# Two-deep pipelining of the radix-rank passes of the edge sort between the Vector and Tensor engines

A Trainium2 kernel in raw Bass, reviewed for correctness before it was run.

## The reference

~~~python
import numpy as np
import jax
import jax.numpy as jnp
def _softmax(x, axis=-1):
    return jax.nn.softmax(x, axis=axis)
def _gelu(x):
    return jax.nn.gelu(x, approximate=True)
def _silu(x):
    return jax.nn.silu(x)
def _sigmoid(x):
    return jax.nn.sigmoid(x)
def _layernorm(x, axis=-1, eps=1e-05):
    m = jnp.mean(x, axis=axis, keepdims=True)
    v = jnp.var(x, axis=axis, keepdims=True)
    return (x - m) / jnp.sqrt(v + eps)
def _scatter_add(tgt, idx, src, axis=0):
    return tgt.at[idx].add(src)
def _segment_sum(src, seg, n):
    return jax.ops.segment_sum(src, seg, n)
kernel_name = 'mk_gnn_ffn_d1_gnn_r64_51fdfd'
def setup_inputs(seed: int=0):
    np.random.seed(seed)
    _w = jnp.asarray
    def _rec_inputs():
        import jax
        import jax.numpy as jnp
        _gk = jax.random.key(seed)
        x = -0.0003713 + 1 * jax.random.normal(jax.random.fold_in(_gk, 1), (50000, 256), jnp.float32)
        _s = jax.random.randint(jax.random.fold_in(_gk, 2), (6250,), 0, 50000, jnp.int32)
        _d = jax.random.randint(jax.random.fold_in(_gk, 3), (6250,), 0, 50000, jnp.int32)
        _loop = jnp.arange(50000, dtype=jnp.int32)
        src = jnp.concatenate([_s, _d, _loop])
        dst = jnp.concatenate([_d, _s, _loop])
        _o = jnp.argsort(dst, stable=True)
        src = src[_o]
        dst = dst[_o]
        return (x, src, dst)
    x, src, dst = _rec_inputs()
    def _L0_gnn_setup():
        import jax, jax.numpy as jnp
        import numpy as np
        N = 50000
        E = 12500
        HIDDEN = 256
        HEADS = 8
        HEAD_DIM = HIDDEN // HEADS
        def _linear_params(key, fan_in, fan_out):
            k1, k2 = jax.random.split(key)
            s = 1.0 / np.sqrt(fan_in)
            W = jax.random.uniform(k1, (fan_in, fan_out), jnp.float32, -s, s)
            b = jax.random.uniform(k2, (fan_out,), jnp.float32, -s, s)
            return (W, b)
        key = jax.random.key(seed)
        ks = jax.random.split(key, 7)
        h = jax.random.normal(ks[0], (N, HIDDEN), jnp.float32)
        row = jnp.sort(jax.random.randint(ks[1], (E,), 0, N))
        col = jax.random.randint(ks[2], (E,), 0, N)
        Wq, bq = _linear_params(ks[3], HIDDEN, HIDDEN)
        Wk, bk = _linear_params(ks[4], HIDDEN, HIDDEN)
        Wv, bv = _linear_params(ks[5], HIDDEN, HIDDEN)
        Wo, bo = _linear_params(ks[6], HIDDEN, HIDDEN)
        return dict(h=h, row=row, col=col, Wq=Wq, bq=bq, Wk=Wk, bk=bk, Wv=Wv, bv=bv, Wo=Wo, bo=bo)
    _L0_gnn_all = _L0_gnn_setup()
    _L0_gnn_in = {k: v for k, v in _L0_gnn_all.items() if k in ('Wq', 'bq', 'Wk', 'bk', 'Wv', 'bv', 'Wo', 'bo')}
    del _L0_gnn_all
    def _L0_ffn_setup():
        import jax, jax.numpy as jnp
        import numpy as np
        B, S, D = (8, 64, 256)
        H = 4 * D
        CAPACITY = 0.5
        key = jax.random.key(seed)
        ks = jax.random.split(key, 6)
        x = jax.random.normal(ks[0], (B, S, D), dtype=jnp.float32)
        attention_mask = jnp.zeros((B, 1, 1, S), dtype=jnp.float32)
        wr = jax.random.normal(ks[1], (D, 1), dtype=jnp.float32) * 0.02
        br = jnp.zeros((1,), dtype=jnp.float32)
        w1 = jax.random.normal(ks[2], (D, H), dtype=jnp.float32) * 0.02
        b1 = jnp.zeros((H,), dtype=jnp.float32)
        w2 = jax.random.normal(ks[3], (H, D), dtype=jnp.float32) * 0.02
        b2 = jnp.zeros((D,), dtype=jnp.float32)
        return {'x': x, 'attention_mask': attention_mask, 'wr': wr, 'br': br, 'w1': w1, 'b1': b1, 'w2': w2, 'b2': b2}
    _L0_ffn_all = _L0_ffn_setup()
    _L0_ffn_in = {k: v for k, v in _L0_ffn_all.items() if k in ('attention_mask', 'wr', 'br', 'w1', 'b1', 'w2', 'b2')}
    del _L0_ffn_all
    return {'x': x, 'src': src, 'dst': dst, 'L0_gnn_Wq': _L0_gnn_in['Wq'], 'L0_gnn_bq': _L0_gnn_in['bq'], 'L0_gnn_Wk': _L0_gnn_in['Wk'], 'L0_gnn_bk': _L0_gnn_in['bk'], 'L0_gnn_Wv': _L0_gnn_in['Wv'], 'L0_gnn_bv': _L0_gnn_in['bv'], 'L0_gnn_Wo': _L0_gnn_in['Wo'], 'L0_gnn_bo': _L0_gnn_in['bo'], 'L0_ffn_attention_mask': _L0_ffn_in['attention_mask'], 'L0_ffn_wr': _L0_ffn_in['wr'], 'L0_ffn_br': _L0_ffn_in['br'], 'L0_ffn_w1': _L0_ffn_in['w1'], 'L0_ffn_b1': _L0_ffn_in['b1'], 'L0_ffn_w2': _L0_ffn_in['w2'], 'L0_ffn_b2': _L0_ffn_in['b2']}
def reference(x, src, dst, L0_gnn_Wq, L0_gnn_bq, L0_gnn_Wk, L0_gnn_bk, L0_gnn_Wv, L0_gnn_bv, L0_gnn_Wo, L0_gnn_bo, L0_ffn_attention_mask, L0_ffn_wr, L0_ffn_br, L0_ffn_w1, L0_ffn_b1, L0_ffn_w2, L0_ffn_b2):
    import jax
    import jax.numpy as jnp
    def _L0_gnn_ref(h, row, col, Wq, bq, Wk, bk, Wv, bv, Wo, bo):
        import jax, jax.numpy as jnp
        import numpy as np
        N = 50000
        E = 12500
        HIDDEN = 256
        HEADS = 8
        HEAD_DIM = HIDDEN // HEADS
        def _linear_params(key, fan_in, fan_out):
            k1, k2 = jax.random.split(key)
            s = 1.0 / np.sqrt(fan_in)
            W = jax.random.uniform(k1, (fan_in, fan_out), jnp.float32, -s, s)
            b = jax.random.uniform(k2, (fan_out,), jnp.float32, -s, s)
            return (W, b)
        n = h.shape[0]
        scaling = HEAD_DIM ** (-0.5)
        q = (h @ Wq + bq).reshape(n, HEADS, HEAD_DIM) * scaling
        k = (h @ Wk + bk).reshape(n, HEADS, HEAD_DIM)
        v = (h @ Wv + bv).reshape(n, HEADS, HEAD_DIM)
        s = jnp.einsum('ehd,ehd->eh', q[row], k[col])
        m = jax.ops.segment_max(s, row, num_segments=n)
        p = jnp.exp(s - m[row])
        denom = jax.ops.segment_sum(p, row, num_segments=n)
        attn = p / denom[row]
        out = jax.ops.segment_sum(attn[:, :, None] * v[col], row, num_segments=n)
        return out.reshape(n, HIDDEN) @ Wo + bo
    def _L0_ffn_ref(x, attention_mask, wr, br, w1, b1, w2, b2):
        import jax, jax.numpy as jnp
        import numpy as np
        B, S, D = (8, 64, 256)
        H = 4 * D
        CAPACITY = 0.5
        b, s, d = x.shape
        weights = (jnp.einsum('bsd,do->bso', x, wr) + br)[..., 0]
        k = max(1, int(CAPACITY * s))
        kk = k - 1 if k > 1 else 1
        _, idx = jax.lax.top_k(weights, k)
        sel_idx = idx[:, :kk]
        sel = jnp.take_along_axis(x, sel_idx[:, :, None], axis=1)
        h = jax.nn.gelu(jnp.einsum('bkd,dh->bkh', sel, w1) + b1)
        y = jnp.einsum('bkh,hd->bkd', h, w2) + b2
        w_sel = jnp.take_along_axis(weights, sel_idx, axis=1)
        y = y * w_sel[..., None]
        batch_idx = jnp.arange(b)[:, None]
        processed = jnp.zeros_like(x).at[batch_idx, sel_idx].set(y)
        return processed + x
    x = x + _L0_gnn_ref(_layernorm(x, axis=-1), src, dst, L0_gnn_Wq, L0_gnn_bq, L0_gnn_Wk, L0_gnn_bk, L0_gnn_Wv, L0_gnn_bv, L0_gnn_Wo, L0_gnn_bo)
    x = x + _L0_ffn_ref(_layernorm(x, axis=-1)[None], L0_ffn_attention_mask, L0_ffn_wr, L0_ffn_br, L0_ffn_w1, L0_ffn_b1, L0_ffn_w2, L0_ffn_b2)[0]
    return x
_drawn_inputs = setup_inputs
def setup_inputs(seed=0):
    import zlib
    import numpy as np
    out = dict(_drawn_inputs(seed))
    spreads = {'L0_ffn_b1': (0.0, 0.8), 'L0_ffn_b2': (0.0, 0.741)}
    factors = {'L0_gnn_bq': 30.901,
     'L0_gnn_bk': 64.0,
     'L0_gnn_bv': 3.037,
     'L0_ffn_wr': 3.944,
     'L0_ffn_w1': 4.655,
     'L0_ffn_w2': 4.342}
    for name, (base, spread) in spreads.items():
        noise = np.random.default_rng([zlib.crc32(name.encode()), seed]).standard_normal(out[name].shape)
        drawn = base * np.exp(spread * noise) if base else spread * noise
        out[name] = jnp.asarray(drawn.astype(out[name].dtype))
    for name, factor in factors.items():
        out[name] = (out[name] * factor).astype(out[name].dtype)
    return out
~~~

## The kernel before

This version passed the check below.

Parts that the change does not touch are left out, as marked.

~~~python
import concourse.bass as bass
from concourse import mybir
from concourse.alu_op_type import AluOpType as ALU
from contextlib import ExitStack
f32 = mybir.dt.float32
bf16 = mybir.dt.bfloat16
i32 = mybir.dt.int32
i16 = mybir.dt.int16
f16 = mybir.dt.float16
u16 = mybir.dt.uint16
ACT = mybir.ActivationFunctionType
AX = mybir.AxisListType.X
IDX = bass.IndirectOffsetOnAxis
ds = bass.ds
P = 128
D = 256
HEADS = 8
HD = D // HEADS
HID = 4 * D
EPS = 1e-5
BIG = 1e30
NONE = 65535
FAR = 70000.0
WS = 32.0
def gnn_ffn_kernel(nc, x, src, dst, Wq, bq, Wk, bk, Wv, bv, Wo, bo, wr, br, w1, b1, w2, b2, out):
    N = x.shape[0]
    E = src.shape[0]
    T = N // P
    REST = N - P * T
    G = 3
    NGRP = T // G
    assert T % (2 * G) == 0 and 0 < REST and REST % 16 == 0
    TC = T + G
    LO = 512
    HI = (N + LO - 1) // LO
    EP = 125
    EC = E // EP
    assert E == EP * EC and EC % 20 == 0
    JC = (-(-E // P) + 7) // 8 * 8
    JB = JC // 4
    assert JB <= P and JC <= 512
    LBASE = P
    LLEN = JC * P + 2 * P
    KK = max(1, N // 2) - 1
    FG = 4
    NFG = -(-KK // (FG * P))
    FC = NFG * FG
    KT = D // P
    HT = HID // P
    SCALE = HD ** -0.5
    qkv_t = nc.dram_tensor("qkv_t", [N, 3 * D], f32, kind="Internal").ap()
    attn_t = nc.dram_tensor("attn_t", [N, D], f32, kind="Internal").ap()
    cnt_t = nc.dram_tensor("cnt_t", [HI * LO, 1], f32, kind="Internal").ap()
    seen_t = nc.dram_tensor("seen_t", [HI * LO, 1], f32, kind="Internal").ap()
    lists = [nc.dram_tensor(f"list_{k}", [LLEN, 2], i32, kind="Internal").ap() for k in range(2)]
    reset_t = nc.dram_tensor("reset_t", [JC, P], f32, kind="Internal").ap()
    norm_t = nc.dram_tensor("norm_t", [N, 4], f32, kind="Internal").ap()
    def grouped(table, w):
        return table[0:P * T, :].rearrange("(p t) c -> p t c", t=T)
    with ExitStack() as ctx:
        def sb(name, shape, dt=f32):
            return ctx.enter_context(nc.sbuf_tensor(name, shape, dt))
        def sem(name):
            return ctx.enter_context(nc.semaphore(name))
        def pair(name):
            return [sem(f"{name}{u}") for u in range(2)]
        wqkv = sb("wqkv", [P, 2, KT, 3 * D], f16)
        wo = sb("wo", [P, KT, D])
        w1s = sb("w1s", [P, 2, KT, HID], f16)
        w2s = sb("w2s", [P, 2, HT, D], f16)
        bqkv = sb("bqkv", [P, 3 * D])
        bos = sb("bos", [P, D])
        b2s = sb("b2s", [P, D])
        b1s = sb("b1s", [P, HT])
        wrs = sb("wrs", [P, D])
        brs = sb("brs", [P, 1])
        ident = sb("ident", [P, P])
        iota = sb("iota", [P, LO], i16)
        digits = sb("digits", [P, 16])
        bits = sb("bits", [P, 16])
        from_here = sb("from_here", [P, P], bf16)
        ones_b = sb("ones_b", [P, P], bf16)
        zeros_b = sb("zeros_b", [P, LO], bf16)
        before = sb("before", [P, P])
        ones = sb("ones", [P, P])
        zeros = sb("zeros", [P, LO])
        eps = sb("eps", [P, 1])
        opened = sb("opened", [16, 16, 16])
        node = sb("node", [P, TC], i32)
        SPACE = 18432
        space = sb("space", [P, SPACE])
        taken = {"early": 0, "late": 0}
        def in_space(when, shape, dt=f32, each=1):
            width = 1
            for n in shape[1:]:
                width *= n
            a = taken[when]
            taken[when] += (width + each - 1) // each
            assert taken[when] <= SPACE
            v = space[0:shape[0], a:taken[when]]
            if dt != f32:
                v = v.bitcast(dt)[:, 0:width]
            names = "abc"[0:len(shape) - 1]
            if len(names) > 1:
                sizes = {n: c for n, c in zip(names, shape[1:])}
                v = v.rearrange(f"p ({' '.join(names)}) -> p {' '.join(names)}", **sizes)
            return v
        def early(*shape, dt=f32, each=1):
            return in_space("early", shape, dt, each)
        def late(*shape, dt=f32, each=1):
            return in_space("late", shape, dt, each)
        bank = [ctx.enter_context(nc.psum_tensor(f"qkv_ps{k}", [P, 1024], f32)) for k in range(2)]
        bank2 = [ctx.enter_context(nc.psum_tensor(f"ps{k}", [P, 512], f32)) for k in range(4)]
        qkv_ps = bank
        tp_ps = bank2[0:2]
        sort_ps = bank2[2:4]
        b_tp_ps = bank2[0:3]
        half = [bank[0][:, 0:512], bank[0][:, 512:1024], bank[1][:, 0:512], bank[1][:, 512:1024]]
        none = early(P, LLEN * 2 // P, dt=i32)
        edge = early(EP, 2, EC, dt=i32)
        edge_f = early(EP, 2, EC)
        is_self = early(EP, EC)
        lo_i = early(EP, EC, dt=i32)
        hi_i = early(EP, EC, dt=i32)
        lo_f = early(EP, EC)
        hi_f = early(EP, EC)
        oh_hi = early(EP, 4, P, dt=bf16, each=2)
        oh_lo = early(EP, 4, LO, dt=bf16, each=2)
        cnt_s = early(HI, LO)
        W = max(EC, JC)
        digit_i = early(P, W, dt=i32)
        digit = early(P, W)
        onehot = early(P, W, dt=bf16, each=2)
        upto = early(P, W)
        place = early(P, W)
        pos = early(P, W)
        pos_i = early(P, W, dt=i32)
        base = sb("base", [P, 1])
        pay = early(P, W, 2, dt=i32)
        row_i = early(P, JC, dt=i32)
        idx_blk = sb("idx_blk", [P, 2, 10], i32)
        pay_blk = sb("pay_blk", [P, 2, 10, 2], i32)
        groups_f = sb("groups_f", [P, 1])
        groups_i = sb("groups_i", [P, 1], i32)
        lst = early(JB, 4, 2 * P, dt=i32)
        lst_f = early(JB, 2, 4, P)
        near = early(JB, 2, 4, 2 * P, dt=i32)
        near_f = early(JB, 2, 4, P)
        reset_s = early(JB, 4, P)
        rows_in = sb("rows_in", [P, 4, G, D])
        xg, ag = rows_in[:, 0:2, :, :], rows_in[:, 2:4, :, :]
        stats = sb("stats", [P, 2, G, 6])
        mv = sb("mv", [P, 2, G, 2])
        sd = sb("sd", [P, 2, G])
        rs = sb("rs", [P, 2, G])
        h = sb("h", [P, 2, G, D])
        ht = sb("ht", [P, 2, G, D])
        ht2 = ht[:, :, :, :].rearrange("p u g d -> p (u g d)").bitcast(f16)\
            .rearrange("p (u s g d) -> p u s g d", u=2, s=2, g=G)
        qkv = sb("qkv", [P, 2, G, 3 * D])
# ... lines 161 to 235 left out
        node_f = late(P, 2, T + 1)
        oh_slot = late(P, 4, 2, P, dt=bf16, each=2)
        oh_col = late(P, 4, FC, dt=bf16, each=2)
        past = late(P, FC)
        chosen = late(P, FC, dt=i32)
# ... lines 241 to 247 left out
        fzt = ends[:, :, :].rearrange("p a c -> p (a c)")[:, 0:2 * KT * FG * P].bitcast(f16)\
            .rearrange("p (u s k n) -> p u s k n", u=2, s=2, k=KT)
        up_ps = [*half[0:2], *[b[:, :] for b in sort_ps]]
        fy = late(P, 2, D)
        consts = sem("consts")
# ... lines 253 to 263 left out
        cnt_stored = sem("cnt_stored")
        sort_oh = sem("sort_oh")
        sort_mm = sem("sort_mm")
        pos_ready = sem("pos_ready")
        groups_ready = sem("groups_ready")
# ... lines 269 to 347 left out
        def _(sp):
# ... lines 349 to 359 left out
            for l in lists:
                sp.dma_start(l.rearrange("(p c) k -> p (c k)", p=P), none[:, :]).then_inc(prefilled, 16)
            sp.dma_start(seen_t.rearrange("(p c) k -> p (c k)", p=HI), zeros[0:HI, :]).then_inc(prefilled, 16)
            def load_x(g, u, tail=False):
                if tail:
                    sp.dma_start(xg[0:REST, u, 0, :], x[P * T:N, :]).then_inc(ax_in[u], 16)
                else:
                    sp.dma_start(xg[:, u, :, :],
                                 grouped(x, D)[:, ds(g * G, G), :]).then_inc(ax_in[u], 16)
            def store_qkv(g, u, tail=False):
                if tail:
                    sp.dma_start(qkv_t[P * T:N, :], qkv[0:REST, u, 0, :]).then_inc(a_stored[u], 16)
                    sp.dma_start(attn_t[P * T:N, :], qkv[0:REST, u, 0, 2 * D:]).then_inc(a_stored[u], 16)
                else:
                    sp.dma_start(grouped(qkv_t, 3 * D)[:, ds(g * G, G), :], qkv[:, u, :, :])\
                      .then_inc(a_stored[u], 16)
                    sp.dma_start(grouped(attn_t, D)[:, ds(g * G, G), :], qkv[:, u, :, 2 * D:])\
                      .then_inc(a_stored[u], 16)
            def a_group(i, u, tail_next=False, load=True):
                g = 2 * i + u
                if load:
# ... lines 381 to 384 left out
            def a_loop(lo, hi):
                with sp.Fori(lo, hi) as i:
                    for u in range(2):
                        a_group(i, u)
# ... lines 389 to 406 left out
            a_group(NGRP // 2 - 2, 0)
            a_group(NGRP // 2 - 2, 1, tail_next=True)
            for u in range(2):
                a_group(NGRP // 2 - 1, u, load=False)
            sp.wait_ge(a_ev, 3 * NGRP + 3)
            store_qkv(NGRP, 0, tail=True)
            load_list(1, 4)
            for k, o in enumerate((-1, 1)):
# ... lines 415 to 423 left out
            def load_rows(c, u, reset_row):
                sp.wait_ge(e_run, c + 1)
                sp.dma_start(row_bc[:, u, :, :].rearrange("p e k -> p (e k)"),
                             rows_of[ds(c + 1, 1), :].partition_broadcast(P)).then_inc(e_row_in[u], 16)
                sp.dma_start(reset_bc[:, u, :],
                             reset_t[ds(reset_row, 1), :].partition_broadcast(HEADS))\
                  .then_inc(e_row_in[u], 16)
            with sp.Fori(0, groups * 4) as i:
                for u in range(2):
                    load_rows(i * 2 + u, u, i * 2 + u)
# ... lines 434 to 439 left out
            def load_b(g, u, tail=False, first=False):
# ... lines 441 to 444 left out
                else:
                    sp.dma_start(ag[:, u, :, :], grouped(attn_t, D)[:, ds(g * G, G), :]).then_inc(b_in[u], 16)
                if not first:
                    sp.wait_ge(b_xb, g - 1)
                if tail:
                    sp.dma_start(xg[0:REST, u, 0, :], x[P * T:N, :]).then_inc(b_xin[u], 16)
                else:
                    sp.dma_start(xg[:, u, :, :], grouped(x, D)[:, ds(g * G, G), :]).then_inc(b_xin[u], 16)
            for u in range(2):
                load_b(u, u, first=True)
            with sp.Fori(0, NGRP // 2 - 1) as i:
                for u in range(2):
                    load_b(i * 2 + (u + 2), u)
            load_b(NGRP, 0, tail=True)
            sp.wait_ge(norm_ready, 1)
            sp.dma_start(grouped(norm_t, 4), norm_s[:, 0:T, :]).then_inc(norm_stored, 16)
            sp.dma_start(norm_t[P * T:N, :], norm_s[0:REST, T, :]).then_inc(norm_stored, 16)
        @block.gpsimd
        def _(pool):
            for k, s in enumerate((*sum(scat, []), *e_sc, *f_sc)):
                pool.dma_start(opened[:, 4 + k, :], x[0:16, 0:16]).then_inc(s, 16)
            table_end = pool.to_reg(N - 1)
            list_end = pool.to_reg(LLEN - 1)
            def alone():
                pool.sem_inc(aside, 1)
            pool.iota(iota[:, :], [[1, LO]], base=0, channel_multiplier=0)
            pool.memset(ones_b[:, :], 1.0)
            pool.memset(zeros_b[:, :], 0.0)
            pool.memset(zeros[:, :], 0.0)
            pool.memset(ones[:, :], 1.0)
            pool.memset(eps[:, :], EPS)
            pool.memset(none[:, :], NONE)
            pool.memset(ident[:, :], 0.0)
            pool.memset(from_here[:, :], -1.0)
            pool.memset(before[:, :], 1.0)
            pool.iota(digits[:, :], [[1, 16]], base=0, channel_multiplier=0,
                      allow_small_or_imprecise_dtypes=True)
            for k in range(16):
                pool.memset(bits[:, k:k + 1], float(1 << (15 - k)))
            pool.iota(node[:, 0:T], [[1, T]], base=0, channel_multiplier=T)
            pool.iota(node[:, T:TC], [[0, G]], base=P * T, channel_multiplier=1)
            pool.drain()
            pool.affine_select(out=ident[:, :], in_=ident[:, :], compare_op=ALU.not_equal, fill=1.0,
                               base=0, pattern=[[-1, P]], channel_multiplier=1)
            pool.affine_select(out=from_here[:, :], in_=from_here[:, :], compare_op=ALU.is_ge, fill=0.0,
                               base=0, pattern=[[-1, P]], channel_multiplier=1)
            pool.affine_select(out=before[:, :], in_=before[:, :], compare_op=ALU.is_gt, fill=0.0,
                               base=0, pattern=[[1, P]], channel_multiplier=-1)
            for t in (ends, rows_in, cntg, fn, cnt_n, seen_n):
                pool.memset(t[:], 0.0)
            pool.iota(pcol[:, :], [[0, 1]], base=0, channel_multiplier=1,
                      allow_small_or_imprecise_dtypes=True)
            pool.affine_select(out=live[:, :], in_=ones[:, 0:1], compare_op=ALU.is_gt, fill=0.0,
                               base=REST, pattern=[[0, 1]], channel_multiplier=-1)
            pool.drain().then_inc(consts, 1)
            pool.wait_ge(prefilled, 48)
            pool.wait_ge(pos_ready, 1)
            def scatter_block(k, u, start, width, n, count, target):
                pool.wait_ge(scat[k][u], count + 16)
                pool.tensor_copy(idx_blk[0:n, u, 0:width], pos_i[0:n, ds(start, width)])
                pool.tensor_copy(pay_blk[0:n, u, 0:width, :], pay[0:n, ds(start, width), :])
                pool.drain()
                for c in range(width):
                    pool.indirect_dma_start(target, IDX(ap=idx_blk[0:n, u, c:c + 1], axis=0),
                                            pay_blk[0:n, u, c, :], None,
                                            bounds_check=list_end, oob_is_err=False)\
                        .then_inc(scat[k][u], 16)
            with pool.Fori(0, EC // 20) as i:
                for u in range(2):
                    scatter_block(0, u, i * 20 + u * 10, 10, EP, i * 160, lists[0])
# ... lines 515 to 519 left out
            for k in range(1, 4):
                pool.wait_ge(pos_ready, k + 1)
                with pool.Fori(0, groups) as i:
                    for u in range(2):
                        scatter_block(k, u, i * 8 + u * 4, 4, P, i * 64, lists[k % 2])
# ... lines 525 to 527 left out
            def index(j, u):
                pool.tensor_copy(gidx[:, u, :], idx_all[:, ds(j, 1), :].rearrange("p a k -> p (a k)"))\
                    .then_inc(e_idx, 1)
            def gather(u):
# ... lines 532 to 538 left out
            for u in range(2):
# ... lines 540 to 543 left out
                gather(u)
            with pool.Fori(0, groups * 4) as i:
                for u in range(2):
                    c = i * 2 + u
                    pool.wait_ge(e_used, c + 1)
                    pool.wait_ge(e_sc[u], i * 32 + 16)
                    pool.tensor_copy(sidx[:, u, :], idx_all[:, ds(c, 1), 2])
                    index(c + 2, u)
                    pool.wait_ge(e_idx, c + 3)
# ... lines 553 to 571 left out
            pool.wait_ge(late_in, 96)
            with pool.Fori(0, NGRP // 2) as i:
                for u in range(2):
                    b_group(i, u)
            b_group(NGRP // 2, 0)
            def f_gather(g, i, u):
                pool.wait_ge(f_sc[u], i * (FG * 16) + 16)
                alone()
                pool.tensor_copy(fidx[:, u, :], chosen[:, ds(g * FG, FG)])
                pool.drain()
                for c in range(FG):
# ... lines 583 to 598 left out
            f_gather(0, 0, 0)
            with pool.Fori(0, (NFG - 1) // 2) as i:
                f_gather(i * 2 + 1, i, 1)
                f_scatter(i * 2, 0)
# ... lines 603 to 613 left out
        def _(act):
            act.dma_start(wo[:, :, :], Wo.rearrange("(k p) n -> p k n", p=P)).then_inc(late_in, 16)
            act.dma_start(b1s[:, :], b1.rearrange("(k p) -> p k", p=P),
                          allow_slow_non_contiguous=True).then_inc(late_in, 16)
            act.dma_start(brs[:, :], br.rearrange("(a n) -> a n", a=1).partition_broadcast(P))\
                .then_inc(late_in, 16)
# ... lines 620 to 634 left out
            def a_dev(g, u):
                act.wait_ge(a_var, g + 1)
                act.activation(sd[:, u, :], mv[:, u, :, 1], ACT.Sqrt, bias=eps[:, 0:1]).then_inc(a_sd, 1)
            def a_group(g, u, ahead=True):
                a_high(g + 1, 1 - u, 0)
                if ahead:
# ... lines 641 to 645 left out
            for k in range(G):
                a_high(0, 0, k)
            with act.Fori(0, NGRP // 2 - 1) as i:
                for u in range(2):
                    a_group(i * 2 + u, u)
# ... lines 651 to 653 left out
            groups = act.value_load(groups_i[0:1, 0:1], min_val=1, max_val=JC // 8)
            with act.Fori(0, groups * 4) as i:
                for u in range(2):
                    c = i * 2 + u
# ... lines 658 to 683 left out
            def b_sum(g, i, u, tail=False):
# ... lines 685 to 692 left out
                else:
                    act.dma_start(grouped(out, D)[:, ds(g * G, G), :], ug[:, u, :, :])\
                        .then_inc(b_stored[u], 16)
            b_ht(0, 0)
            b_ht(1, 1)
            b_dev(0, 0)
            r = NGRP // 2 - 1
            with act.Fori(0, r) as i:
                for u in range(2):
                    g = i * 2 + u
# ... lines 703 to 713 left out
            b_norm(NGRP, 0)
            b_sum(NGRP, r + 1, 0, tail=True)
            def f_trans(g, u):
                for c in range(FG):
                    act.wait_ge(f_tp, FG * g + c + 1)
                    act.activation(fzt[:, u, 0, :, c * P:(c + 1) * P],
                                   tp_ps[c % 2][:, 0:D].rearrange("p (k n) -> p k n", k=KT), ACT.Copy)\
                        .then_inc(f_zh, 1)
            def f_gelu(g, u):
                for k in range(HT):
                    act.wait_ge(f_m1, HT * g + k + 1)
                    for dest in (fh[:, u, 0, k, :], up_ps[k % 4]):
                        last = act.activation(dest, up_ps[k % 4], ACT.Gelu_apprx_tanh,
                                              bias=b1s[:, k:k + 1], scale=1 / WS)
                    last.then_inc(f_g, 1)
            f_trans(0, 0)
            r = (NFG - 1) // 2
            with act.Fori(0, r) as i:
                for u in range(2):
                    f_gelu(i * 2 + u, u)
                    f_trans(i * 2 + (u + 1), 1 - u)
            f_gelu(2 * r, 0)
            if NFG % 2 == 0:
                f_trans(NFG - 1, 1)
                f_gelu(NFG - 1, 1)
        @block.tensor
        def _(pe):
            pe.wait_ge(consts, 1)
            for s in (hist_free, ch_free):
                pe.sem_inc(s, 4)
            def rank_pass(k, n, w):
                with pe.Fori(0, 16) as d:
                    pe.wait_ge(sort_oh, d + (16 * k + 1))
                    pe.matmul(sort_ps[0][0:n, 0:w], from_here[0:n, 0:n], onehot[0:n, 0:w],
                              start=True, stop=True)
                    pe.matmul(sort_ps[1][0:n, 0:w], ones_b[0:n, 0:n], onehot[0:n, 0:w],
                              start=True, stop=True).then_inc(sort_mm, 1)
            def turn_list(k, parts):
                pe.wait_ge(list_f, k)
                for s, dest in parts:
                    for b in range(4):
                        last = pe.transpose(dest[:, b * JB:(b + 1) * JB], s[:, b, :], ident[0:JB, 0:JB])
                last.then_inc(list_t, 1)
            def split_product(ps, terms):
                steps = [(a, b, k) for k in terms for a, b in ((0, 0), (0, 1), (1, 0))]
                for n, (a, b, (lhs, rhs)) in enumerate(steps):
                    last = pe.matmul(ps, lhs(a), rhs(b), start=(n == 0), stop=(n == len(steps) - 1))
                return last
            def a_trans(g, u, k):
                n = u * G + k
                if k == 0:
                    pe.wait_ge(a_h, g + 1)
                pe.wait_ge(a_ht, 3 * g + k + 1)
                for c in range(KT):
                    last = pe.transpose(tp_ps[n % 2][:, c * P:(c + 1) * P],
                                        h[:, u, k, c * P:(c + 1) * P], ident[:, :])
                last.then_inc(a_tp, 1)
            def a_proj(g, u, k):
                pe.wait_ge(a_ht, 3 * g + k + 3)
                pe.wait_ge(a_ev, 3 * g + k + 1)
                ps = qkv_ps[(u * G + k) % 2]
                for a, b in ((0, 2 * D), (2 * D, 3 * D)):
                    last = split_product(ps[:, a:b],
                                         [(lambda s, c=c: ht2[:, u, s, k, c * P:(c + 1) * P],
# ... lines 778 to 784 left out
            def a_loop(lo, hi):
                with pe.Fori(lo, hi) as i:
                    for u in range(2):
                        a_group(i, u)
# ... lines 789 to 792 left out
            a_loop(cuts[0], cuts[1])
            hist = sort_ps[0][:, 0:LO]
            pe.matmul(hist, zeros_b[0:EP, 0:P], zeros_b[0:EP, :], start=True, stop=False)
            with pe.Fori(0, EC // 4) as i:
                for k in range(4):
                    pe.wait_ge(hist_oh, i * 4 + k + 1)
                    pe.matmul(hist, oh_hi[:, k, :], oh_lo[:, k, :], start=False, stop=False)\
                        .then_inc(hist_free, 1)
            pe.matmul(hist, zeros_b[0:EP, 0:P], zeros_b[0:EP, :], start=False, stop=True)\
                .then_inc(hist_done, 1)
            for p, (lo, hi) in enumerate(((cuts[1], cuts[2]), (cuts[2], cuts[3]), (cuts[3], NGRP // 2))):
                turn_list(p + 1, ((lst_f[:, 0], sort_ps[0]), (lst_f[:, 1], sort_ps[1])))
                rank_pass(p + 1, P, JC)
                a_loop(lo, hi)
            for k in range(G):
                a_proj(NGRP, 0, k)
            turn_list(4, ((lst_f[:, 0], sort_ps[0]), (lst_f[:, 1], sort_ps[1]),
                          (near_f[:, 0], tp_ps[0]), (near_f[:, 1], tp_ps[1])))
            pe.wait_ge(groups_ready, 1)
# ... lines 812 to 816 left out
            turn_scores(0)
            with pe.Fori(0, groups * 4) as i:
                for u in range(2):
                    c = i * 2 + u
                    pe.wait_ge(e_state, c + 1)
                    pe.matmul(half[3][:, 0:2 * HEADS + D], carrym[:, u, :], state[:, 1 - u, :],
                              start=True, stop=True)
                    pe.wait_ge(e_run, c + 3)
                    pe.sem_inc(aside, 1)
                    pe.transpose(half[1][:, 0:HEADS], run[:, u, :], ident[0:HEADS, 0:HEADS])\
                        .then_inc(e_rt, 1)
                    pe.wait_ge(e_runt, c + 1)
                    pe.matmul(half[2][:, 0:HEADS], lastm[:, u, :], runt[:, :], start=True, stop=True)\
                        .then_inc(e_max, 1)
                    pe.wait_ge(e_pv, c + 1)
                    pe.matmul(tp_ps[0][:, 0:D + HEADS], same[:, u, :], pv[:, :], start=True, stop=True)\
                        .then_inc(e_sum, 1)
                    turn_scores(c + 1)
# ... lines 835 to 852 left out
            for k in range(G):
                b_proj(0, 0, k)
                b_trans(1, 0, 1, k)
            with pe.Fori(0, NGRP // 2 - 1) as i:
                for u in range(2):
                    for k in range(G):
# ... lines 859 to 863 left out
            for k in range(G):
                b_proj(NGRP, 0, k)
            with pe.Fori(0, 32) as s:
                pe.wait_ge(t_cnt, s + 1)
                pe.matmul(half[1][:, 0:1], ones[:, :], cntc[:, :], start=True, stop=True)\
                    .then_inc(t_sum, 1)
            for s, m in ((32, ones), (33, before), (34, before), (35, ones), (36, before)):
                pe.wait_ge(t_cnt, s + 1)
                pe.matmul(half[1][:, 0:1], m[:, :], cntc[:, :], start=True, stop=True)\
                    .then_inc(t_sum, 1)
            def list_column(k, wait, **flags):
                pe.wait_ge(ch_oh, wait)
                for s in range(2):
                    last = pe.matmul(sort_ps[s][:, 0:FC], oh_slot[:, k, s, :], oh_col[:, k, :], **flags)
                last.then_inc(ch_free, 1)
            for s in range(2):
                pe.matmul(sort_ps[s][:, 0:FC], zeros_b[:, 0:P], zeros_b[:, 0:FC], start=True, stop=False)
            with pe.Fori(0, T // 4) as i:
                for k in range(4):
                    list_column(k, i * 4 + k + 1, start=False, stop=False)
            for k in range(T // 4 * 4, T):
                list_column(k % 4, k + 1, start=False, stop=False)
            list_column(T % 4, T + 1, start=False, stop=True)
            pe.drain().then_inc(ch_done, 1)
            def f_trans(g, u):
# ... lines 889 to 903 left out
            def f_down(g, u, c):
                pe.wait_ge(f_y, FG * g + c + 1)
                split_product(half[2 + c % 2][:, 0:D],
                              [(lambda s, k=k: fh[:, u, s, k, c * P:(c + 1) * P],
                                lambda s, k=k: w2s[:, s, k, :]) for k in range(HT)]).then_inc(f_m2, 1)
            def f_group(g, u, ahead=True):
                f_up(g, u)
                pe.wait_ge(f_h, HT * g + HT + 4)
# ... lines 912 to 919 left out
            r = (NFG - 1) // 2
            with pe.Fori(0, r) as i:
                for u in range(2):
                    f_group(i * 2 + u, u)
# ... lines 924 to 927 left out
        def _(dve):
# ... lines 929 to 931 left out
            dve.sem_inc(f_h, 4)
            for s in e_out:
                dve.sem_inc(s, 1)
            dve.memset(state[:], 0.0)
            dve.memset(run[:], -BIG)
            dve.memset(idx_all[:], NONE)
            dve.memset(col_row[:], NONE)
            dve.memset(col_last[:], 0.0)
            dve.sem_inc(e_run, 2)
            dve.memset(col_carry[:], -1.0)
            dve.drain().then_inc(e_state, 1)
            dve.wait_ge(edges_in, 32)
            dve.tensor_copy(edge_f[:, :, :], edge[:, :, :])
            dve.tensor_scalar(lo_i[:, :], edge[:, 0, :], LO - 1, None, ALU.bitwise_and)
            dve.tensor_scalar(hi_i[:, :], edge[:, 0, :], LO.bit_length() - 1, None, ALU.logical_shift_right)
            for k in range(2):
                dve.tensor_copy(pay[0:EP, 0:EC, k], edge[:, k, :])
            dve.drain()
            dve.tensor_tensor(is_self[:, :], edge_f[:, 0, :], edge_f[:, 1, :], ALU.is_equal)
            dve.tensor_copy(lo_f[:, :], lo_i[:, :])
            dve.tensor_copy(hi_f[:, :], hi_i[:, :])
            dve.drain()
            dve.scalar_tensor_tensor(lo_f[:, :], lo_f[:, :], 1.0, is_self[:, :], ALU.add, ALU.mult)
            dve.drain()
            dve.tensor_scalar(lo_f[:, :], lo_f[:, :], -1.0, None, ALU.add)
            dve.drain()
            def rank_pass(k, n, w):
                dve.memset(base[:, :], float(LBASE))
                dve.memset(pos[0:n, 0:w], FAR)
                dve.drain()
                with dve.Fori(0, 16) as d:
                    dve.tensor_scalar(onehot[0:n, 0:w], digit[0:n, 0:w], digits[0:n, ds(d, 1)], None,
                                      ALU.is_equal).then_inc(sort_oh, 1)
                    dve.wait_ge(sort_mm, d + (16 * k + 1))
                    dve.tensor_tensor_scan(upto[0:n, 0:w], sort_ps[1][0:n, 0:w], zeros[0:n, 0:w],
                                           base[0:n, 0:1], ALU.add, ALU.add)
                    dve.drain()
                    dve.tensor_tensor(place[0:n, 0:w], upto[0:n, 0:w], sort_ps[0][0:n, 0:w], ALU.add)
                    dve.tensor_copy(base[0:n, :], upto[0:n, w - 1:w])
                    dve.drain()
                    dve.copy_predicated(pos[0:n, 0:w], onehot[0:n, 0:w].bitcast(u16), place[0:n, 0:w])
                    dve.drain()
                dve.tensor_copy(pos_i[0:n, 0:w], pos[0:n, 0:w]).then_inc(pos_ready, 1)
            def list_floats(k):
                dve.wait_ge(list_in, 16 * k + (32 if k == 4 else 0))
                for s in range(2):
                    dve.tensor_copy(lst_f[:, s, :, :],
                                    lst[:, :, :].rearrange("j b (e k) -> j b e k", k=2)[:, :, :, s])
                    if k == 4:
                        dve.tensor_copy(near_f[:, s, :, :],
                                        near[:, s, :, :].rearrange("j b (e k) -> j b e k", k=2)[:, :, :, 0])
                dve.drain().then_inc(list_f, 1)
                dve.wait_ge(list_t, k)
            def list_pass(k):
                list_floats(k)
                dve.tensor_copy(row_i[:, :], sort_ps[0][:, 0:JC])
                dve.tensor_copy(pay[:, 0:JC, 0], sort_ps[0][:, 0:JC])
                dve.tensor_copy(pay[:, 0:JC, 1], sort_ps[1][:, 0:JC])
                dve.drain()
                dve.tensor_scalar(digit_i[:, 0:JC], row_i[:, :], 4 * k, 15, ALU.logical_shift_right,
                                  ALU.bitwise_and)
                dve.drain()
                dve.tensor_copy(digit[:, 0:JC], digit_i[:, 0:JC])
                dve.drain()
                rank_pass(k, P, JC)
            dve.tensor_scalar(digit_i[0:EP, 0:EC], edge[:, 0, :], 15, None, ALU.bitwise_and)
            dve.drain()
            dve.wait_ge(consts, 1)
            dve.scalar_tensor_tensor(digit[0:EP, 0:EC], is_self[:, :], 16.0, digit_i[0:EP, 0:EC],
                                     ALU.mult, ALU.add)
            dve.drain()
            rank_pass(0, EP, EC)
            dve.tensor_scalar(groups_f[0:1, :], base[0:1, :], -float(LBASE), 1.0, ALU.add, ALU.max)
            dve.drain()
            dve.tensor_scalar(groups_i[0:1, :], groups_f[0:1, :], 8.0 * P - 1, None, ALU.add)
# ... lines 1007 to 1029 left out
            def a_evac(g, u, k):
                dve.wait_ge(a_mm, 3 * g + k + 1)
                dve.scalar_tensor_tensor(qkv[:, u, k, :], qkv_ps[(u * G + k) % 2][:, 0:3 * D], 1 / WS,
                                         bqkv[:, :], ALU.mult, ALU.add).then_inc(a_ev, 1)
            def a_group(i, u, ahead=True):
                g = 2 * i + u
                dve.wait_ge(a_stored[u], 32 * i + 16)
# ... lines 1037 to 1046 left out
            def a_loop(lo, hi):
                with dve.Fori(lo, hi) as i:
                    for u in range(2):
                        a_group(i, u)
# ... lines 1051 to 1059 left out
            a_loop(cuts[0], cuts[1])
            with dve.Fori(0, EC // 4) as i:
                for k in range(4):
                    dve.wait_ge(hist_free, i * 4 + k + 1)
                    dve.tensor_scalar(oh_hi[:, k, :], iota[0:EP, 0:P], hi_f[:, ds(i * 4 + k, 1)], None,
                                      ALU.is_equal)
                    dve.tensor_scalar(oh_lo[:, k, :], iota[0:EP, :], lo_f[:, ds(i * 4 + k, 1)], None,
                                      ALU.is_equal).then_inc(hist_oh, 1)
            dve.wait_ge(hist_done, 1)
            dve.tensor_copy(cnt_s[:, :], sort_ps[0][0:HI, 0:LO]).then_inc(cnt_ready, 1)
            list_pass(1)
            a_loop(cuts[1], cuts[2])
# ... lines 1072 to 1080 left out
            list_floats(4)
            row_ps, col_ps, prev_ps, next_ps = [b[:, 0:JC] for b in (*sort_ps, *tp_ps)]
            dve.tensor_copy(col_row[:, 0:JC], row_ps)
            dve.tensor_copy(col_next[:, 0:JC], next_ps)
# ... lines 1085 to 1089 left out
            dve.tensor_tensor(col_last[:, 0:JC], col_row[:, 0:JC], col_next[:, 0:JC], ALU.not_equal)
            dve.tensor_tensor(col_next[:, 0:JC], col_row[:, 0:JC], col_next[:, 0:JC], ALU.is_equal)
            dve.drain()
            dve.scalar_tensor_tensor(col_next[:, 0:JC], col_next[:, 0:JC], FAR, col_row[:, 0:JC],
# ... lines 1094 to 1192 left out
            def b_dots(g, u):
                dve.wait_ge(b_z, g + 1)
                for k in range(G):
                    dve.tensor_tensor_reduce(out=zt[:, 1 - u, k, :], in0=zt[:, 1 - u, k, :], in1=wrs[:, :],
                                             scale=1.0, scalar=0.0, op0=ALU.mult, op1=ALU.add,
                                             accum_out=wst[:, 1 - u, k:k + 1])
            def b_step(g, u, ahead=True):
                if ahead:
                    b_x(g + 1, 1 - u)
# ... lines 1202 to 1369 left out
            def f_out(g, i, u, c):
# ... lines 1371 to 1378 left out
                if c == FG - 1:
                    last.then_inc(f_o, 1)
            def f_group(g, i, u, ahead=True):
                f_hlow(g, u)
                if ahead:
# ... lines 1384 to 1399 left out
_INS = ["x", "src", "dst", "L0_gnn_Wq", "L0_gnn_bq", "L0_gnn_Wk", "L0_gnn_bk", "L0_gnn_Wv", "L0_gnn_bv",
        "L0_gnn_Wo", "L0_gnn_bo", "L0_ffn_wr", "L0_ffn_br", "L0_ffn_w1", "L0_ffn_b1", "L0_ffn_w2",
        "L0_ffn_b2"]
def kernel(**inputs):
# ... lines 1404 to 1408 left out
    for name in _INS:
        a = np.ascontiguousarray(inputs[name])
        arrays[f"in_{name}"] = a
        args.append(nc.dram_tensor(f"in_{name}", a.shape, mybir.dt.from_np(a.dtype),
                                   kind="ExternalInput").ap())
    shape = arrays["in_x"].shape
    out = nc.dram_tensor("out", shape, f32, kind="ExternalOutput").ap()
# ... lines 1416 to 1419 left out
~~~

## The change

The edge sort ranks each 4-bit digit in 16 trips, and until now each trip ran one-hot, matmul and scan strictly in turn. The change keeps two one-hot buffers and two pairs of PSUM banks. The Vector engine can then mark digit value d+1 while the Tensor engine multiplies for value d. The second bank pair is borrowed from the projection accumulators, which are idle during a ranking pass, and the Tensor engine waits for the pass to end before it uses them for projections again. A 17th digit column gives the last trip something harmless to mark ahead, and one drain per trip is dropped.

~~~diff
--- before.py
+++ after.py
@@ -75,9 +75,9 @@
         wrs = sb("wrs", [P, D])
         brs = sb("brs", [P, 1])
         ident = sb("ident", [P, P])
         iota = sb("iota", [P, LO], i16)
-        digits = sb("digits", [P, 16])
+        digits = sb("digits", [P, 17])
         bits = sb("bits", [P, 16])
         from_here = sb("from_here", [P, P], bf16)
         ones_b = sb("ones_b", [P, P], bf16)
         zeros_b = sb("zeros_b", [P, LO], bf16)
@@ -114,8 +114,9 @@
         qkv_ps = bank
         tp_ps = bank2[0:2]
         sort_ps = bank2[2:4]
         b_tp_ps = bank2[0:3]
+        rank_ps = [[b[:, :] for b in sort_ps], [b[:, 0:512] for b in bank]]
         half = [bank[0][:, 0:512], bank[0][:, 512:1024], bank[1][:, 0:512], bank[1][:, 512:1024]]
         none = early(P, LLEN * 2 // P, dt=i32)
         edge = early(EP, 2, EC, dt=i32)
         edge_f = early(EP, 2, EC)
@@ -129,9 +130,9 @@
         cnt_s = early(HI, LO)
         W = max(EC, JC)
         digit_i = early(P, W, dt=i32)
         digit = early(P, W)
-        onehot = early(P, W, dt=bf16, each=2)
+        onehot = early(P, 2, W, dt=bf16, each=2)
         upto = early(P, W)
         place = early(P, W)
         pos = early(P, W)
         pos_i = early(P, W, dt=i32)
@@ -476,9 +477,9 @@
             pool.memset(none[:, :], NONE)
             pool.memset(ident[:, :], 0.0)
             pool.memset(from_here[:, :], -1.0)
             pool.memset(before[:, :], 1.0)
-            pool.iota(digits[:, :], [[1, 16]], base=0, channel_multiplier=0,
+            pool.iota(digits[:, :], [[1, 17]], base=0, channel_multiplier=0,
                       allow_small_or_imprecise_dtypes=True)
             for k in range(16):
                 pool.memset(bits[:, k:k + 1], float(1 << (15 - k)))
             pool.iota(node[:, 0:T], [[1, T]], base=0, channel_multiplier=T)
@@ -741,14 +742,16 @@
             pe.wait_ge(consts, 1)
             for s in (hist_free, ch_free):
                 pe.sem_inc(s, 4)
             def rank_pass(k, n, w):
-                with pe.Fori(0, 16) as d:
-                    pe.wait_ge(sort_oh, d + (16 * k + 1))
-                    pe.matmul(sort_ps[0][0:n, 0:w], from_here[0:n, 0:n], onehot[0:n, 0:w],
-                              start=True, stop=True)
-                    pe.matmul(sort_ps[1][0:n, 0:w], ones_b[0:n, 0:n], onehot[0:n, 0:w],
-                              start=True, stop=True).then_inc(sort_mm, 1)
+                with pe.Fori(0, 8) as i:
+                    for u in range(2):
+                        pe.wait_ge(sort_oh, i * 2 + (u + 17 * k + 1))
+                        pe.matmul(rank_ps[u][0][0:n, 0:w], from_here[0:n, 0:n], onehot[0:n, u, 0:w],
+                                  start=True, stop=True)
+                        pe.matmul(rank_ps[u][1][0:n, 0:w], ones_b[0:n, 0:n], onehot[0:n, u, 0:w],
+                                  start=True, stop=True).then_inc(sort_mm, 1)
+                pe.wait_ge(pos_ready, k + 1)
             def turn_list(k, parts):
                 pe.wait_ge(list_f, k)
                 for s, dest in parts:
                     for b in range(4):
@@ -955,23 +958,28 @@
             dve.drain()
             dve.tensor_scalar(lo_f[:, :], lo_f[:, :], -1.0, None, ALU.add)
             dve.drain()
             def rank_pass(k, n, w):
+                def mark(d, u):
+                    dve.tensor_scalar(onehot[0:n, u, 0:w], digit[0:n, 0:w], digits[0:n, ds(d, 1)], None,
+                                      ALU.is_equal).then_inc(sort_oh, 1)
                 dve.memset(base[:, :], float(LBASE))
                 dve.memset(pos[0:n, 0:w], FAR)
                 dve.drain()
-                with dve.Fori(0, 16) as d:
-                    dve.tensor_scalar(onehot[0:n, 0:w], digit[0:n, 0:w], digits[0:n, ds(d, 1)], None,
-                                      ALU.is_equal).then_inc(sort_oh, 1)
-                    dve.wait_ge(sort_mm, d + (16 * k + 1))
-                    dve.tensor_tensor_scan(upto[0:n, 0:w], sort_ps[1][0:n, 0:w], zeros[0:n, 0:w],
-                                           base[0:n, 0:1], ALU.add, ALU.add)
-                    dve.drain()
-                    dve.tensor_tensor(place[0:n, 0:w], upto[0:n, 0:w], sort_ps[0][0:n, 0:w], ALU.add)
-                    dve.tensor_copy(base[0:n, :], upto[0:n, w - 1:w])
-                    dve.drain()
-                    dve.copy_predicated(pos[0:n, 0:w], onehot[0:n, 0:w].bitcast(u16), place[0:n, 0:w])
-                    dve.drain()
+                mark(0, 0)
+                with dve.Fori(0, 8) as i:
+                    for u in range(2):
+                        mark(i * 2 + (u + 1), 1 - u)
+                        dve.wait_ge(sort_mm, i * 2 + (u + 16 * k + 1))
+                        dve.tensor_tensor_scan(upto[0:n, 0:w], rank_ps[u][1][0:n, 0:w], zeros[0:n, 0:w],
+                                               base[0:n, 0:1], ALU.add, ALU.add)
+                        dve.drain()
+                        dve.tensor_tensor(place[0:n, 0:w], upto[0:n, 0:w], rank_ps[u][0][0:n, 0:w], ALU.add)
+                        dve.tensor_copy(base[0:n, :], upto[0:n, w - 1:w])
+                        dve.drain()
+                        dve.copy_predicated(pos[0:n, 0:w], onehot[0:n, u, 0:w].bitcast(u16),
+                                            place[0:n, 0:w])
+                dve.drain()
                 dve.tensor_copy(pos_i[0:n, 0:w], pos[0:n, 0:w]).then_inc(pos_ready, 1)
             def list_floats(k):
                 dve.wait_ge(list_in, 16 * k + (32 if k == 4 else 0))
                 for s in range(2):
~~~

## The check

The check is the build for the chip, then a run in the instruction-level simulator with its race detector on. The run must end, and the outputs must be finite and agree with the reference within bounds. The ways it can end:

A. it passes
B. a data race: two accesses to the same memory (SBUF, PSUM or DRAM) that nothing orders, a PSUM bank conflict among them
C. a semaphore race: a wait that different increments can meet, or an increment or clear that is not ordered with a wait and can change what the wait sees
D. deadlock or hang: instructions wait on each other for ever, whether the build finds the cycle, the simulator stops, or the run times out
E. NaN or inf turns up in an output or on the way
F. wrong values: finite, but they differ from the reference by more than the check allows
G. a read of memory that was never written or still holds another tile's data, or an access out of bounds
H. the build refuses the kernel: no space, an operand or instruction that the hardware rules do not allow, or a check of the builder such as low-precision accumulation
I. the chip stops the program with an error

## The review, before the run

Sizes: E = 62500, so EC = 500, JC = 496 and W = 500.

**Semaphore counts.**
- `sort_oh` rises 17 times per pass: `mark(0, 0)` plus 16 marks in the loop. Mark d of pass k brings it to 17k+d+1, which is what `i * 2 + (u + 17 * k + 1)` asks for.
- The unused mark 16 brings it to 17k+17. The next pass first waits for 17k+18, so the spare increment releases nothing.
- `sort_mm` still rises 16 times per pass, against waits of d+16k+1.
- `pos_ready` rises once per pass, so the new PE wait of k+1 is exact.

**Deadlock.** After its last `sort_mm` wait, DVE runs to `then_inc(pos_ready, 1)` without waiting on anything. The PE wait at the end of `rank_pass` therefore always ends.

**`onehot`, PE against DVE.** Mark d+1 overwrites the half that PE read in trip d-1. DVE waited for that trip's `sort_mm` before reaching this point. The halves are 1000 bytes apart, aligned and disjoint.

**`onehot`, DVE against itself.** This is the place that deserves the least trust. `copy_predicated` of trip d reads `onehot[0:n, u, 0:w]`. The next DVE instruction, the following trip's mark, writes that same half, and the drain between them is gone.
- It is a write after a read on one in-order engine, not a read after a write.
- The version that passed already has this form. `dve.tensor_tensor(col_last..., col_next, ALU.not_equal)` is followed at once by a `tensor_tensor` that writes `col_next`.
- ScalarE does the same on `up_ps` in `f_gelu`.

**DVE reads after writes.**
- `base`, `upto` and `place` each keep a drain between producer and consumer.
- Successive `pos` writes are separated by the next trip's two drains. The drain after the loop covers `tensor_copy(pos_i...)`.
- `mark(0, 0)` is far ahead of its own `copy_predicated`, with drains between.

**PSUM inside a pass.** PE writes `rank_ps[u]` for trip d after mark d. DVE issues mark d in trip d-1, after the drain that follows trip d-2's reads of that pair. Meanwhile DVE reads the other pair. `bank2[2]` and `bank2[3]` are one bank each. `bank[0][:, 0:512]` and `bank[1][:, 0:512]` are the first banks of two-bank tensors. All four are distinct, so the bank × quadrant collision rule of the Trainium skill's "PSUM — Partial Sum Buffer" page is not met.

**Borrowed banks, entering a pass.** `a_evac` is the reader of `qkv_ps`. DVE runs `a_loop` before `list_pass`, and `a_group` waits for the store of the same `qkv[:, u]` slot, which places the evacuation of group g in that group. Drains and then a mark follow before PE may write. Pass 0 must precede any projection.

**Borrowed banks, leaving a pass.** `a_proj` waits only on `a_ht` and `a_ev`, which would not cover DVE's trip-15 reads. `pe.wait_ge(pos_ready, k + 1)` does cover them. `a_trans` and the ACT reads use `tp_ps`, which ranking does not touch. Every rank matmul has `start=True, stop=True`, so no accumulation group stays open.

**Indices and initialisation.** The largest mark index is 7·2+2 = 16, inside 17 columns. `iota` fills all 17, and DVE waits on `consts` before pass 0. Self edges in pass 0 have digits 16 and up, so the spare mark can set ones. Neither PE nor `copy_predicated` uses them before the next `mark(0, 0)`.

**Space.** The listed `early` buffers now total about 17916 words of 18432, 250 more than before. `digits` grows by four bytes. Later early buffers move up 250 words under the `late` overlay. The hidden late layout cannot be checked fully. The late buffers probably belong to later phases.

**Build and numerics.** Slicing `[0:n, u, 0:w]` gives a 2-D operand with a same-width bitcast. At most 500 fp32 columns fit a bank. The arithmetic of ranks is unchanged.

Chances: A 88%, B 5%, C 1%, D 1%, E 0.5%, F 2%, G 1%, H 1%, I 0.5%.

Forecast: A.

## The result

The version failed with a data race.

~~~text
RaceCondition: Single-core race (core 0)
WRITE(space) without proper synchronization with prior op READ(space) which is DVE instruction #26, but this WRITE is only synchronized with DVE instructions through #25.
Prior Instruction I-3242 : DVE CopyPredicated out=[dt.float32@space_set+9788:[[18432, 125], [1, 500]]] in=[dt.uint16@space_set+16576:[[36864, 125], [1, 500]], dt.float32@space_set+9288:[[18432, 125], [1, 500]]] 
Current Instruction I-3243 : DVE TensorScalarPtr out=[dt.bfloat16@space_set+16576:[[36864, 125], [1, 500]]] in=[dt.float32@space_set+7788:[[18432, 125], [1, 500]], dt.float32@digits_set:R[DVE_tmp_3248][[17, 125], [1, 1]]] op0=AluOpType.is_equal reverse0=False op1=AluOpType.bypass reverse1=False apply_transpose=False is_tensor_scalar_addr=False is_scalar_tensor_tensor=False is_tensor_tensor_scan=False negate_second_output=False  update:S[sort_oh]++1
~~~

## The repair

A later version passed the same check. Against the failing version:

~~~diff
--- before.py
+++ after.py
@@ -962,23 +962,23 @@
                 def mark(d, u):
                     dve.tensor_scalar(onehot[0:n, u, 0:w], digit[0:n, 0:w], digits[0:n, ds(d, 1)], None,
                                       ALU.is_equal).then_inc(sort_oh, 1)
                 dve.memset(base[:, :], float(LBASE))
                 dve.memset(pos[0:n, 0:w], FAR)
                 dve.drain()
                 mark(0, 0)
                 with dve.Fori(0, 8) as i:
                     for u in range(2):
-                        mark(i * 2 + (u + 1), 1 - u)
                         dve.wait_ge(sort_mm, i * 2 + (u + 16 * k + 1))
                         dve.tensor_tensor_scan(upto[0:n, 0:w], rank_ps[u][1][0:n, 0:w], zeros[0:n, 0:w],
                                                base[0:n, 0:1], ALU.add, ALU.add)
                         dve.drain()
+                        mark(i * 2 + (u + 1), 1 - u)
                         dve.tensor_tensor(place[0:n, 0:w], upto[0:n, 0:w], rank_ps[u][0][0:n, 0:w], ALU.add)
                         dve.tensor_copy(base[0:n, :], upto[0:n, w - 1:w])
                         dve.drain()
                         dve.copy_predicated(pos[0:n, 0:w], onehot[0:n, u, 0:w].bitcast(u16),
                                             place[0:n, 0:w])
                 dve.drain()
                 dve.tensor_copy(pos_i[0:n, 0:w], pos[0:n, 0:w]).then_inc(pos_ready, 1)
             def list_floats(k):
                 dve.wait_ge(list_in, 16 * k + (32 if k == 4 else 0))
~~~

## Which parts matter

Each of these was run through the same check:

- only the part of the repair at lines 971 to 971 (from `mark(i * 2 + (u + 1), 1 - u)`) of the failing version: deadlocked ("DeadlockException: Deadlock detected! / simulate(): machine quiescent with 15 timeline(s) still parked — deadlock: /   core 0 I-1060: parked on SemWait { wait: SyncWait { sync_type: semaphore, id: 134, ant_name: Some("a_var"), wait_mode: sem_ge_imm, wait_value: Some(1), wait_reg: None }, receive_overhead_ns: 8 }")
- only the part of the repair at lines 976 to 976 (from `dve.tensor_tensor(place[0:n, 0:w], upto[0:n, 0:w], rank_ps[u][0][0:n, `) of the failing version: failed with a data race, as before

## Why

**The two instructions.** The tool names a `CopyPredicated` (I-3242) and the `TensorScalarPtr` numbered directly after it (I-3243), both on DVE. The first reads a uint16 mask at `space_set+16576`, and the second writes bf16 at the same offset and updates `sort_oh`. They are `dve.copy_predicated(pos[0:n, 0:w], onehot[0:n, u, 0:w].bitcast(u16), ...)` and the `tensor_scalar` inside `mark`. The shape of 125 partitions by 500 is that of `rank_pass(0, EP, EC)`.

**Which half.** `digit` sits at word 7788 and is 500 words wide, so `onehot` starts at word 8288, which is uint16 offset 16576. The clash is therefore on half 0. The second half would begin at 17076. Half 0 is read by `copy_predicated` in the `u = 0` step and written by `mark(i * 2 + (u + 1), 1 - u)` in the `u = 1` step, where `1 - u` is 0.

**Order of events.** In the `u = 0` step, DVE drains and then issues `copy_predicated`, which reads half 0 as the mask for its digit. The step ends there, because the per-trip drain was moved out of the loop. The next DVE instruction is the mark for two digits later, into half 0.

The message says the write is ordered only through DVE instruction #25, while the read is #26. This agrees with the last drain standing before `copy_predicated`. The `sort_mm` wait comes after the mark, so it cannot help. It would not help in any case, since it follows the matmuls and says nothing of `copy_predicated`. The step from `u = 1` to the next `u = 0` has the same shape on half 1.

Two halves are enough against PE. They leave no distance between DVE's own last read of a half and its next write to it.

**The repair.** It is a move of one line. `mark` now follows the scan and its `dve.drain()`. Between `copy_predicated` on a half and the next mark on it there now stand the wait, the scan and that drain. This is a real ordering, not a silenced check. The per-trip drain stays out, and the check passes with another drain in between. The cost is overlap: the next digit's matmul is no longer released before the current scan.

**The partial runs.** Adding the new mark alone kept the race, because the early mark still follows `copy_predicated`.

Removing the early mark alone deadlocked, because only `mark(0, 0)` remains and `sort_oh` stops at 1 in pass 0. PE's first step is met, and its second needs `sort_oh` at 2. DVE finishes its first step and waits in its second for `sort_mm` at 2, which PE would raise only once `sort_oh` had reached 2. The `a_var` wait that the tool prints is one of 15 parked timelines. It fits a wait downstream of the stalled pass. That run says the marks are needed and nothing about the race.

The 17 digit columns, the borrowed banks and the `pos_ready` wait are unchanged by the repair and have no part in the fault. A drain put back after `copy_predicated` should also order the two (not run).

**Not settled.** The passing version has a `tensor_tensor` that reads `col_next`, followed at once by one that writes it, and the checker accepted that. There the writer also reads the bytes it writes. Here the mark only writes the bytes of the half, and the access dtypes and the instruction kind differ too. No run shows which difference decides.

## On a chip

Nothing shown settles it. The Trainium skill's page "VectorE: DVE Perf Modes" reports stale data between two DVE instructions for a read after a write, gives no measurement of a write after a read, and says that an instruction which is not held starts before the pipe empties. The TensorE page calls the DVE queue strict FIFO. If the mark's writes did overtake the mask reads, `copy_predicated` would use the mask of the digit two later, and some edges of its own digit could keep `FAR` or a wrong position, but no page or run shows that happening.

## The review in hindsight

The review found the exact pair, called it the place of least trust, and gave B only 5%. The step that went wrong is what was drawn from "It is a write after a read on one in-order engine, not a read after a write." The sentence is true, but the review took it as a reason for the race detector to excuse the pair.

The support offered was a precedent: the `col_next` pair, and `up_ps` in `f_gelu`. Both are real and both passed. But in both the writer also reads the bytes it writes, while `mark` reads only `digit` and `digits`. The match in form was not examined that far, so a precedent with a visible difference was given too much weight.

The code gave a stronger hint. The old loop ended each trip with `dve.drain()` directly after `copy_predicated`, and the next instruction was the one-hot write. That drain was the only thing ordering the two. The change deleted it and left the next write to the same half in the same adjacent position, so the second half had removed nothing from DVE's own hazard.

The counts of `sort_oh`, `sort_mm` and `pos_ready` and the PSUM reasoning are consistent with the repaired version passing with those parts unchanged.

## What to carry to other kernels

When a drain is dropped from a pipelined loop, list every pair it ordered, write-after-read on the same engine included, and find what now orders each pair, such as another drain or a wait on the first instruction's completion. Two buffers that separate a producer from another engine may still leave the producer's own last read and next write adjacent; look for what orders those two. Before leaning on a passing precedent for an undrained pair, compare the operands and the roles of both instructions; even a match does not prove that anything orders them.
